# A change to a kernel

A Trainium2 kernel in raw Bass. Each change is traced through the code before it is run; then its result is given, and at the end why.

## The inputs

From the reference program:

~~~python
kernel_name = 'mk_flamingo_gated_d1_seqx_r8_be3f0d'
~~~

The reference program's inputs, by name, type and shape:

~~~text
x: float32 [128, 64, 128]
ctx_1024: float32 [128, 64, 128]
itok_BxS_8_8191: int32 [128, 64]
itok_BxS2_1_8191: int32 [128, 64]
mask_BxSxS2_if1: int32 [128, 64, 64]
g_xattn: float32 [1]
g_ffn: float32 [1]
L0_xattn_W_q: float32 [128, 128]
L0_xattn_W_k: float32 [128, 128]
L0_xattn_W_v: float32 [128, 128]
L0_xattn_W_o: float32 [128, 128]
L0_ffn_gamma: float32 [128]
L0_ffn_beta: float32 [128]
L0_ffn_w_q: float32 [2048, 128]
L0_ffn_keys: float32 [8, 32, 2, 128]
L0_ffn_key_in: float32 [1024, 128]
L0_ffn_key_out: float32 [1024, 128]
~~~

## The kernel

This version passes the check below. Parts that the changes do not touch are left out, as marked.

~~~python
import concourse.bass as bass
from concourse import mybir
from contextlib import ExitStack
import numpy as np
F32 = mybir.dt.float32
BF16 = mybir.dt.bfloat16
F16 = mybir.dt.float16
I32 = mybir.dt.int32
U16 = mybir.dt.uint16
ALU = mybir.AluOpType
ACT = mybir.ActivationFunctionType
AX = mybir.AxisListType
P = 128
B, S, D = 128, 64, 128
T = B * S // P
H, HD = 16, 8
HG = H // 4
HP = H // 2
FH, NK, K8 = 8, 32, 8
LO = NK * NK // P
QROWS, KROWS = 9, 6
ROWS = QROWS + KROWS
G4 = 4
PAIRS = [(a, b) for a in range(K8) for b in range(K8) if (a + 1) * (b + 1) <= K8]
NC = len(PAIRS)
BLOCKS = [(0, slice(0, 1), slice(0, 8)), (8, slice(1, 2), slice(0, 4)), (12, slice(2, 4), slice(0, 2)),
          (16, slice(4, 8), slice(0, 1))]
HALF = P // 2
Q32 = P // 4
MASKED = -1.0e30
EPS = 1e-5
W_SCALE = 2.0 ** 14
W2_SCALE = 2.0 ** 11
QK_SCALE = 2.0 ** 4
SCORE = QK_SCALE ** 2
SLOPES = [float(np.float32((2.0 ** (-8.0 / H)) ** i)) for i in range(1, H + 1)]
def bf16_parts(v):
    out, rest = [], np.asarray(v, np.float32)
    for _ in range(3):
        top = (rest.view(np.uint32) & np.uint32(0xFFFF0000)).view(np.float32)
        out.append(top)
        rest = rest - top
    return out
def shape_constants():
    s = bf16_parts(-np.asarray(SLOPES, np.float32) * np.float32(SCORE))
    slope_rows = np.stack([np.repeat(s[j], S) for _ in range(3) for j in range(3)])
    of_batch = np.zeros((KROWS, P), np.float32)
    of_batch[0:3, 0:S] = 1.0
    of_batch[3:6, S:P] = 1.0
    copy = (np.arange(P) // HD) % 4
    low = -np.stack([copy >= 2, copy % 2 == 1], 1).astype(np.float32)
    return np.ascontiguousarray(slope_rows, np.float32), of_batch, np.ascontiguousarray(low)
def wait(eng, sem, value):
    if not (isinstance(value, int) and value <= 0):
        eng.wait_ge(sem, value)
def steps(eng, body, n, lead=2, tail=2):
    for i in range(lead):
        body(i, i // 2, i % 2)
    with eng.Fori(lead // 2, (n - tail) // 2) as j:
        for par in range(2):
            body(2 * j + par, j, par)
    for i in range(n - tail, n):
        body(i, i // 2, i % 2)
class Chain:
    def __init__(self, eng, sem, start=0):
        self.eng, self.sem, self.base, self.n = eng, sem, start, 0
    def at(self, base):
        self.base, self.n = base, 0
    def add(self, ins):
        self.n += 1
        ins.then_inc(self.sem, 1)
    def settle(self, but=0):
        wait(self.eng, self.sem, self.base + self.n - but)
    def link(self, ins):
        self.add(ins)
        self.settle()
def rows(ap, count):
    s = list(ap.shape)
    return ap.unsqueeze(len(s)).broadcast_to(s + [count])
def gated_block(nc, x, ctx, qpos, kpos, mask, g_x, g_f, wq, wk, wv, wo, gamma, beta, w_ffn, keys,
                key_in, key_out, slope_rows, of_batch, low_rows, out):
    x_t = x.rearrange("(i c) s d -> (c s) i d", c=2)
    ctx_t = ctx.rearrange("(i c) s d -> i (c s) d", c=2)
    mask_t = mask.rearrange("(i c) q k -> (c q) i k", c=2)
    out_t = out.rearrange("(i c) s d -> (c s) i d", c=2)
    krows_d = nc.dram_tensor("krows_d", (B, 3, H * S), BF16, kind="Internal").ap()
    qrows_d = nc.dram_tensor("qrows_d", (B, 3, 3, S), BF16, kind="Internal").ap()
# ... lines 88 to 90 left out
    with es:
        def sb(name, shape, dt=F32):
            return es.enter_context(nc.sbuf_tensor(name, shape, dt))[:]
        def sem(name):
            return es.enter_context(nc.semaphore(name))
        X = sb("X", [P, T, D])
        ZT = sb("ZT", [P, T * P])
        idf = sb("idf", [P, P])
        idb = sb("idb", [P, P], BF16)
        idh = sb("idh", [P, P], F16)
        stats = sb("stats", [P, T, 6])
        lnt = sb("lnt", [P, 3, T])
        mean = sb("mean", [P, T])
        rstd = sb("rstd", [P, T])
        W2 = sb("W2", [P, 2 * FH * NK])
        kinT = sb("kinT", [P, LO, P])
# ... lines 107 to 110 left out
        A = sb("A", [P, 2, P, HALF], F16)
        WORDS = 24576
        AR = sb("AR", [P, WORDS])
        def carver(area, total, start=0):
            at = [start]
            def carve(shape, dt=F32):
                n = int(np.prod(shape[1:]))
                words = n if dt in (F32, I32) else (n + 1) // 2
                v = area[0:shape[0], at[0]:at[0] + words]
                at[0] += (words + 7) // 8 * 8
                assert at[0] <= total, at[0]
                if dt != F32:
                    v = v.bitcast(dt)
                if len(shape) > 2:
                    names = "abcd"[:len(shape) - 1]
                    v = v.rearrange(f"p ({' '.join(names)}) -> p {' '.join(names)}",
                                    **{c: shape[1 + q] for q, c in enumerate(names)})
                return v
# ... lines 129 to 145 left out
        E = carve([P, H, S])
        ET = carve([P, HP, P])
# ... lines 148 to 165 left out
        carve, at = carver(AR, WORDS)
        iota = carve([P, P, HALF], F16)
        iotaL = carve([P, LO, P], F16)
        hi16 = carve([P, T // 2, P], F16)
        lo16 = carve([P, T // 2, P], F16)
        w1 = carve([P, T // 2, P], F16)
        w2 = carve([P, T // 2, P], F16)
        shared = at[0]
        zb = [carve([P, 4, D]) for _ in range(2)]
        xs = [carve([P, P]) for _ in range(2)]
        sim = [carve([P, 2, FH, NK]) for _ in range(2)]
        s8 = [carve([P, 2, FH, K8]) for _ in range(2)]
        i8 = carve([P, 2, G4 * FH, K8], U16)
        i8f = carve([P, 2, G4 * FH, K8], F16)
        cand = [carve([P, FH, NC]) for _ in range(2)]
        ccode = carve([P, G4 * FH, NC], F16)
        val = carve([P, G4 * FH, K8])
        pk = carve([P, G4 * FH, K8], U16)
        planes = carve([P, NC, G4 * FH, K8], F16)
        wgt = carve([P, G4 * FH, K8])
        wnorm = carve([P, G4 * FH, K8])
        wsum = carve([P, G4 * FH])
        codeT = carve([P, 2, P], U16)
        codeHL = carve([P, 2, 2, P], U16)
        wRest = carve([P, 2, P])
        wFull = carve([P, 2, P])
        carve, at = carver(AR, WORDS, shared)
        Bm = [carve([P, 2, 2, LO, P], F16) for _ in range(2)]
        oh = carve([P, 2, LO, P], F16)
        GG = [carve([P, LO, 2, P]) for _ in range(2)]
        p2 = [carve([P, LO, 2, Q32]) for _ in range(2)]
        Pt = [carve([P, LO, 2, Q32]) for _ in range(2)]
        yb = [carve([P, 2, D]) for _ in range(2)]
        PS = es.enter_context(nc.psum_tensor("PS", [P, 8, 512], F32))[:]
        in_x, in_w, in_p, in_m = (sem("in_" + n) for n in "xwpm")
        ids, zeros, const_rows, prep = sem("ids"), sem("zeros"), sem("const_rows"), sem("prep")
        w_T, w_T_sb, w2_ps, w2_sb, gates_ok = (sem(n) for n in ("w_T", "w_T_sb", "w2_ps", "w2_sb", "gates_ok"))
        parts_ok, parts_out, std_in, std_out = (sem(n) for n in ("parts_ok", "parts_out", "std_in", "std_out"))
        ctx_in = [sem(f"ctx_in{n}") for n in range(2)]
        rows_in = [sem(f"rows_in{n}") for n in range(2)]
        xn_ready, in_T, in_T_sb = sem("xn_ready"), sem("in_T"), sem("in_T_sb")
        q_ps, k_ps, v_ps, q_hi, k_hi, q_sb, k_sb, v_sb = (
            sem(n) for n in ("q_ps", "k_ps", "v_ps", "q_hi", "k_hi", "q_sb", "k_sb", "v_sb"))
        mask_ok, shifted, probs = (sem(n) for n in ("mask_ok", "shifted", "probs"))
        e_T, e_T_sb, av_ok, attn_ok = (sem(n) for n in ("e_T", "e_T_sb", "av_ok", "attn_ok"))
        attn_T, attn_T_sb, wo_ok, x2_ok, stat_ok = (
            sem(n) for n in ("attn_T", "attn_T_sb", "wo_ok", "x2_ok", "stat_ok"))
        dve0, dve1, dve2 = (sem(f"dve{n}") for n in range(3))
        z_ok, z_T, z_sb, z_stat, bn_ok = (sem(n) for n in ("z_ok", "z_T", "z_sb", "z_stat", "bn_ok"))
        xs_ok, sim_ps, sim_sb = (sem(n) for n in ("xs_ok", "sim_ps", "sim_sb"))
        idx_ok, val_ok, ccode_ok, planes_ok, diff_ok, exp_ok, rsum_ok = (
            sem(n) for n in ("idx_ok", "val_ok", "ccode_ok", "planes_ok", "diff_ok", "exp_ok", "rsum_ok"))
        picks_ok, picks_T, picks_sb, split_ok, hl_ok, w_ok, rest_ok, oh_zero = (
            sem(n) for n in ("picks_ok", "picks_T", "picks_sb", "split_ok", "hl_ok", "w_ok", "rest_ok", "oh_zero"))
        iota_ok = sem("iota_ok")
        picks_hot = sem("picks_hot")
        a_ok, p_ps, p2_sb, pt_ok, g_ok = (sem(n) for n in ("a_ok", "p_ps", "p2_sb", "pt_ok", "g_ok"))
        o_ps, gel_sb, f_ps, y_ok = (sem(n) for n in ("o_ps", "gel_sb", "f_ps", "y_ok"))
        row_tile, poolc = sem("row_tile"), sem("poolc")
        oh_ok, lo_hot = sem("oh_ok"), sem("lo_hot")
        y_out = [sem(f"y_out{n}") for n in range(2)]
        def placed(gi, part):
            two = PS[:, 2 * (gi % 2):2 * (gi % 2) + 2, :].rearrange("p b n -> p (b n)")
            return two.rearrange("p (t a c l) -> p l a c t", a=2, c=2, l=LO)[:, :, :, part, :]
        block = es.enter_context(nc.Block())
        XPIECE = 8
        @block.sync
        def _(sp):
            sp.dma_start(posI[:, 0, :], qpos).then_inc(in_p, 16)
            sp.dma_start(posI[:, 1, :], kpos).then_inc(in_p, 16)
            sp.dma_start(srow_f, slope_rows).then_inc(in_p, 16)
            sp.dma_start(brow_f, of_batch).then_inc(in_p, 16)
            sp.dma_start(low, low_rows).then_inc(in_p, 16)
            for n, w in enumerate((wq, wk, wv, wo)):
                sp.dma_start(wnat[:, n, :], w).then_inc(in_w, 16)
            sp.dma_start(gates[:, 0:1], g_x.unsqueeze(0).broadcast_to([P, 1])).then_inc(in_w, 16)
            sp.dma_start(gates[:, 1:2], g_f.unsqueeze(0).broadcast_to([P, 1])).then_inc(in_w, 16)
            sp.dma_start(bn[:, 0:1], gamma.unsqueeze(1)).then_inc(in_w, 16)
            sp.dma_start(bn[:, 1:2], beta.unsqueeze(1)).then_inc(in_w, 16)
            sp.dma_start(wfn, w_ffn.rearrange("(m p) d -> p m d", p=P)).then_inc(in_w, 16)
            for a in range(2):
                sp.dma_start(keyn[:, a, :, :], keys[4 * a:4 * a + 4].rearrange("h k a d -> (h k) a d")).then_inc(in_w, 16)
            sp.dma_start(kinn, key_in.rearrange("(p l) d -> p l d", l=LO)).then_inc(in_w, 16)
            sp.dma_start(kout, key_out.rearrange("(p l) d -> p l d", l=LO)).then_inc(in_w, 16)
            for n in range(0, T, XPIECE):
                sp.dma_start(X[:, n:n + XPIECE, :], x_t[:, n:n + XPIECE, :]).then_inc(in_x, 16)
            sp.dma_start(maskI, mask_t).then_inc(in_m, 16)
            sp.wait_ge(parts_ok, 1)
            sp.dma_start(krows_d, kparts).then_inc(parts_out, 16)
            for b in range(3):
                sp.dma_start(qrows_d[:, :, b, :], qparts).then_inc(parts_out, 16)
            for par in range(2):
                sp.dma_start(lrow[par][QROWS:ROWS, :], brow_b).then_inc(const_rows, 16)
            sp.wait_ge(parts_out, 64)
            def load(i, j, par):
                wait(sp, in_T, i - 1)
                sp.dma_start(cb[par], ctx_t[i, :, :]).then_inc(ctx_in[par], 16)
                wait(sp, row_tile, 4 * i - 4)
                sp.dma_start(rrow[par][QROWS:ROWS, :], krows_t[i, :, :]).then_inc(rows_in[par], 16)
                sp.dma_start(lrow[par][0:QROWS, :].rearrange("r (c q) -> r c q", c=2), qrows_t[i, :, :, :]).then_inc(rows_in[par], 16)
            steps(sp, load, T)
            def store(p, j, par):
                wait(sp, y_ok, p + 1)
                sp.dma_start(out_t[:, bass.ds(2 * p, 2), :], yb[par]).then_inc(y_out[par], 16)
            steps(sp, store, T // 2)
            for par in range(2):
                sp.wait_ge(y_out[par], 16 * T // 4)
        @block.gpsimd
        def _(pool):
            pool.memset(idf, 0.0).then_inc(ids, 1)
            pool.memset(idb, 0.0).then_inc(ids, 1)
            pool.memset(idh, 0.0).then_inc(ids, 1)
            pool.wait_ge(ids, 3)
            for m in (idf, idb, idh):
                pool.affine_select(out=m, in_=m, compare_op=ALU.not_equal, fill=1.0, base=0,
                                   pattern=[[-1, P]], channel_multiplier=1).then_inc(ids, 1)
            for m in Vb:
                pool.memset(m, 0.0).then_inc(zeros, 1)
            pool.wait_ge(zeros, 2)
            for par in range(2):
# ... lines 286 to 294 left out
            def weight_rest(g):
                wait(pool, picks_sb, g + 1)
                pool.nop(nofuse=True)
                pool.tensor_tensor(wRest, wFull, w1[:, bass.ds(2 * g, 2), :], ALU.subtract).then_inc(rest_ok, 1)
            def candidates(g, first=False):
                if not first:
                    weight_rest(g - 1)
                wait(pool, idx_ok, G4 * g + G4)
                pool.nop(nofuse=True)
                pool.tensor_scalar(i8f[:, 0], i8[:, 0], float(NK), 1.0, ALU.mult, ALU.mult).then_inc(poolc, 1)
                pool.tensor_copy(i8f[:, 1], i8[:, 1]).then_inc(poolc, 1)
                wait(pool, poolc, 2 * g + 2)
# ... lines 307 to 319 left out
                for c, (a, b) in enumerate(PAIRS):
                    k0 = (a + 1) * (b + 1) - 1
                    last = pool.tensor_tensor(planes[:, c, :, k0:K8], planes[:, c, :, k0:K8],
                                              rows(ccode[:, :, c], K8 - k0), ALU.mult)
                last.then_inc(planes_ok, 1)
                wait(pool, rsum_ok, g + 1)
                wait(pool, picks_T, g)
                pool.tensor_tensor(wnorm, wgt, rows(wsum, K8), ALU.mult).then_inc(picks_ok, 1)
            candidates(0, first=True)
            candidates(1)
            with pool.Fori(2, T // G4) as g:
                candidates(g)
            weight_rest(T // G4 - 1)
# ... lines 333 to 337 left out
            def lo_hots(p, buf, q):
                wait(pool, oh_ok, p + 1)
                wait(pool, p_ps, 4 * p + 2 * q - 6)
                pool.nop(nofuse=True)
                toks = slice(HALF * q, HALF * q + HALF)
                for part, w in enumerate((w1, w2)):
                    last = pool.tensor_tensor(Bm[buf][:, :, part, :, toks], oh[:, :, :, toks],
                                              w[:, bass.ds(p, 1), toks].unsqueeze(1).broadcast_to([P, 2, LO, HALF]), ALU.mult)
                last.then_inc(lo_hot, 1)
            def weigh(p, par, gi):
                wait(pool, pt_ok, 4 * p + gi + 1)
                wait(pool, gel_sb, 4 * p + 4)
                g = GG[par][:, :, :, Q32 * gi:Q32 * gi + Q32]
                pool.tensor_tensor(g, g, Pt[gi % 2], ALU.mult).then_inc(g_ok, 1)
            lo_hots(0, 0, 0)
            lo_hots(0, 0, 1)
            def step(p, j, par):
                more = not (isinstance(p, int) and p == T // 2 - 1)
                weigh(p, par, 0)
                weigh(p, par, 1)
                if more:
                    lo_hots(p + 1, 1 - par, 0)
                weigh(p, par, 2)
                weigh(p, par, 3)
                if more:
                    lo_hots(p + 1, 1 - par, 1)
            steps(pool, step, T // 2)
        @block.scalar
        def _(act):
            act.wait_ge(in_w, 16 * 13)
            act.activation(gates[:, 2:4], gates[:, 0:2], ACT.Tanh).then_inc(gates_ok, 1)
            act.wait_ge(std_in, 1)
            act.activation(lnt[:, 2, :], lnt[:, 1, :], ACT.Sqrt).then_inc(std_out, 1)
            def inputs_out(i):
                wait(act, in_T, i + 1)
                wait(act, v_ps, i)
                act.activation(xT, PS[:, 0, 0:P], ACT.Copy)
                src = PS[:, 0, P:2 * P].rearrange("p (b k) -> p b k", b=2)
                act.activation(cT, src.unsqueeze(2).broadcast_to([P, 2, 2, S]), ACT.Copy).then_inc(in_T_sb, 1)
            def q_high(i):
                wait(act, q_ps, i + 1)
                wait(act, row_tile, 4 * i)
                act.activation(Qp.rearrange("p a b -> p (a b)"), PS[:, 1, :], ACT.Copy).then_inc(q_hi, 1)
            def k_high(i):
                wait(act, k_ps, i + 1)
                wait(act, row_tile, 4 * i)
                act.activation(Kp.rearrange("p a b -> p (a b)"), PS[:, 2, :], ACT.Copy).then_inc(k_hi, 1)
            def v_out(i, par):
                wait(act, v_ps, i + 1)
                wait(act, av_ok, i - 1)
                for h2 in range(2):
                    r = slice(64 * h2, 64 * h2 + 64)
                    src = PS[r, 0, 256:512].rearrange("p (b h a d) -> p b h a d", b=2, h=HP, a=2)
                    last = act.activation(Vb[par][r, :, :, h2, 0:HD], src[:, :, :, h2, :], ACT.Copy)
                last.then_inc(v_sb, 1)
# ... lines 393 to 395 left out
            act.wait_ge(zeros, 6)
            v_out(0, 0)
            inputs_out(1)
            Ef = E.rearrange("p h k -> p (h k)")
            ETf = ET.rearrange("p h k -> p (h k)")
            def step(i, j, par):
                last = isinstance(i, int) and i == T - 1
                if not last:
                    q_high(i + 1)
                for n in range(2):
                    wait(act, shifted, 2 * i + n + 1)
                    act.activation(Ef[:, 512 * n:512 * n + 512], Ef[:, 512 * n:512 * n + 512], ACT.Exp,
                                   scale=1.0 / SCORE).then_inc(probs, 1)
                    if n == 0 and not last:
                        k_high(i + 1)
                if not last:
                    v_out(i + 1, 1 - par)
                if not (isinstance(i, int) and i < 2):
                    attn_out(i - 2)
                wait(act, av_ok, i)
                for n in range(2):
                    wait(act, e_T, 2 * i + n + 1)
                    act.activation(ETf[:, 512 * n:512 * n + 512], PS[:, 5 + n, :], ACT.Copy).then_inc(e_T_sb, 1)
                if not (isinstance(i, int) and i >= T - 2):
                    inputs_out(i + 2)
            def attn_out(i):
                wait(act, attn_T, i + 1)
                wait(act, wo_ok, i)
                act.activation(aT, PS[:, 1, 0:P], ACT.Copy).then_inc(attn_T_sb, 1)
            steps(act, step, T, lead=4)
            attn_out(T - 2)
            attn_out(T - 1)
            act.wait_ge(std_in, 2)
            act.activation(lnt[:, 2, :], lnt[:, 1, :], ACT.Sqrt).then_inc(std_out, 1)
            def z_out(c, j, par):
                wait(act, z_T, c + 1)
                act.activation(ZT[:, bass.ds(c * 512, 512)], PS[:, par, :], ACT.Copy).then_inc(z_sb, 1)
            steps(act, z_out, T // 4)
            act.wait_ge(std_in, 3)
            act.activation(bn[:, 7:8], bn[:, 4:5], ACT.Sqrt).then_inc(std_out, 1)
            act.wait_ge(bn_ok, 1)
            act.wait_ge(z_sb, T // 4)
            def picks_out(g):
                wait(act, picks_T, g + 1)
                wait(act, split_ok, g)
                wait(act, rest_ok, g)
                act.activation(codeT.rearrange("p a b -> p (a b)"), PS[:, 2, 0:256], ACT.Copy)
                weights = PS[:, 2, 256:512].rearrange("p (a b) -> p a b", a=2)
                act.activation(w1[:, bass.ds(2 * g, 2), :], weights, ACT.Copy, scale=W_SCALE)
                act.activation(wFull, weights, ACT.Copy, scale=W_SCALE).then_inc(picks_sb, 1)
            def lists_out(g):
                wait(act, split_ok, g + 1)
                act.activation(hi16[:, bass.ds(2 * g, 2), :], codeHL[:, 0], ACT.Copy)
                act.activation(lo16[:, bass.ds(2 * g, 2), :], codeHL[:, 1], ACT.Copy).then_inc(hl_ok, 1)
                wait(act, rest_ok, g + 1)
                act.activation(w2[:, bass.ds(2 * g, 2), :], wRest, ACT.Copy, scale=W2_SCALE).then_inc(w_ok, 1)
            def normed(i, par):
                wait(act, sim_ps, i - 1)
                act.activation(xs[par], ZT[:, bass.ds(i * P, P)], ACT.Identity, bias=bn[:, 6:7],
                               scale=bn[:, 5:6]).then_inc(xs_ok, 1)
            normed(0, 0)
            def exponentials(g):
                wait(act, diff_ok, g + 1)
                act.activation(wgt, wgt, ACT.Exp).then_inc(exp_ok, 1)
            def select(g, first=False, second=False, last=False):
                for k in range(G4):
                    i = G4 * g + k
                    if not (last and k == G4 - 1):
                        normed(i + 1, (k + 1) % 2)
                    wait(act, sim_ps, i + 1)
# ... lines 466 to 475 left out
            select(1, second=True)
            with act.Fori(2, T // G4 - 1) as g:
                select(g)
            select(T // G4 - 1, last=True)
# ... lines 480 to 483 left out
            def second_part(p, gi):
                n = 4 * p + gi
                wait(act, p_ps, n + 1)
                wait(act, pt_ok, n - 1)
                act.activation(p2[gi % 2], placed(gi, 1),
                               ACT.Copy, scale=1.0 / W2_SCALE).then_inc(p2_sb, 1)
            def gelu(p, par, k):
                m = 4 * p + k
                wait(act, o_ps, m + 1)
                wait(act, f_ps, p - 1)
                act.activation(GG[par][:, 2 * k:2 * k + 2].rearrange("p l h t -> p (l h t)"), PS[:, 4 + k % 2, :],
                               ACT.Gelu).then_inc(gel_sb, 1)
# ... lines 496 to 499 left out
            def step2(p, j, par):
                second_part(p, 2)
                second_part(p, 3)
                if not (isinstance(p, int) and p == T // 2 - 1):
                    for k in range(4):
                        gelu(p + 1, 1 - par, k)
                    second_part(p + 1, 0)
                    second_part(p + 1, 1)
            steps(act, step2, T // 2)
        @block.tensor
        def _(pe):
            pe.wait_ge(ids, 6)
            pe.wait_ge(in_w, 16 * 13)
            for n in range(4):
                last = pe.transpose(PS[:, 0, n * P:n * P + P], wnat[:, n, :], idf)
# ... lines 515 to 530 left out
            def inputs_T(i, j, par):
                wait(pe, xn_ready, i + 1)
                wait(pe, ctx_in[par], 16 * (j + 1))
                wait(pe, v_sb, i)
                pe.transpose(PS[:, 0, 0:P], xnb[par], idf)
                pe.transpose(PS[:, 0, P:2 * P], cb[par], idf).then_inc(in_T, 1)
# ... lines 537 to 553 left out
            def scores(i, j, par):
# ... lines 555 to 565 left out
                for k, r4 in enumerate((0, 2, 1, 3)):
# ... lines 567 to 569 left out
                    for g in range(HG):
                        c = (4 * (r4 % 2) + g) * S
                        for b in range(2):
                            last = pe.matmul(PS[64 * b:64 * b + 64, 3 + n, c:c + S],
                                             Qp[r, g, 64 * b:64 * b + 64], Kp[r, g, 64 * b:64 * b + 64],
                                             start=False, stop=(k >= 2 and g == HG - 1), skip_group_check=True)
                    last.then_inc(row_tile, 1)
            def probs_T(i):
                for n in range(2):
                    wait(pe, probs, 2 * i + n + 1)
                    wait(pe, e_T_sb, 2 * i + n - 1)
                    for c in range(4):
                        p = 4 * n + c
                        last = pe.transpose(PS[:, 5 + n, c * P:c * P + P],
                                            E[:, 2 * p:2 * p + 2, :].rearrange("p h k -> p (h k)"), idf)
                    last.then_inc(e_T, 1)
            def values(i, par):
                wait(pe, e_T_sb, 2 * i + 2)
                wait(pe, v_sb, i + 1)
                wait(pe, attn_ok, i)
                for p in range(HP):
                    for b in range(2):
                        last = pe.matmul(PS[64 * b:64 * b + 64, 7, 18 * p:18 * p + 18], ET[:, p, 64 * b:64 * b + 64],
                                         Vb[par][:, b, p].rearrange("p a d -> p (a d)"), start=True, stop=True)
                last.then_inc(av_ok, 1)
            def attn_turn(i):
                wait(pe, attn_ok, i + 1)
                wait(pe, attn_T_sb, i)
                wait(pe, q_sb, min(i + 4, T) if isinstance(i, int) else i + 4)
                pe.transpose(PS[:, 1, 0:P], attn.rearrange("p h d -> p (h d)"), idf).then_inc(attn_T, 1)
            def attn_wo(i):
                wait(pe, attn_T_sb, i + 1)
                wait(pe, x2_ok, i)
                wait(pe, k_sb, min(i + 4, T) if isinstance(i, int) else i + 4)
                pe.matmul(PS[:, 2, 0:P], aT, WoT, start=True, stop=True).then_inc(wo_ok, 1)
            inputs_T(0, 0, 0)
            project(0)
            inputs_T(1, 0, 1)
            def step(i, j, par):
                scores(i, j, par)
                if not (isinstance(i, int) and i == T - 1):
                    project(i + 1)
                if not (isinstance(i, int) and i == 0):
                    values(i - 1, 1 - par)
                if not (isinstance(i, int) and i < 2):
                    attn_turn(i - 2)
                probs_T(i)
                if not (isinstance(i, int) and i < 2):
                    attn_wo(i - 2)
                if not (isinstance(i, int) and i >= T - 2):
                    inputs_T(i + 2, j + 1, par)
            steps(pe, step, T, lead=4)
            values(T - 1, 1)
            attn_turn(T - 2)
            attn_wo(T - 2)
            attn_turn(T - 1)
            attn_wo(T - 1)
            pe.wait_ge(x2_ok, T)
            def z_turn(c, j, par):
                wait(pe, z_ok, c + 1)
                wait(pe, z_sb, c - 1)
                for k in range(4):
                    last = pe.transpose(PS[:, par, k * P:k * P + P], zb[par][:, k, :], idf)
                last.then_inc(z_T, 1)
            steps(pe, z_turn, T // 4)
            pe.wait_ge(z_sb, T // 4)
            pe.wait_ge(z_stat, T // 4)
            def picks_turn(g):
                wait(pe, picks_sb, g)
                wait(pe, planes_ok, g + 1)
                for q in range(2):
                    cols = slice(16 * q, 16 * q + 16)
                    for c in range(NC):
                        pe.matmul(PS[:, 2, q * P:q * P + P], planes[:, c, cols, :].rearrange("p a b -> p (a b)"), idh,
                                  start=(c == 0), stop=(c == NC - 1))
                wait(pe, picks_ok, g + 1)
                for q in range(2):
                    cols = slice(16 * q, 16 * q + 16)
                    last = pe.transpose(PS[:, 2, 256 + q * P:256 + q * P + P],
                                        wnorm[:, cols, :].rearrange("p a b -> p (a b)"), idf)
                last.then_inc(picks_T, 1)
            def sims(g, first=False):
                for k in range(G4):
                    i = G4 * g + k
                    wait(pe, xs_ok, i + 1)
                    wait(pe, sim_sb, i - 1)
                    pe.matmul(PS[:, k % 2, :], xs[k % 2], W2, start=True, stop=True).then_inc(sim_ps, 1)
                    if k == 3 and not first:
                        picks_turn(g - 1)
            sims(0, first=True)
            sims(1)
            with pe.Fori(2, T // G4) as g:
                sims(g)
            picks_turn(T // G4 - 1)
            pe.wait_ge(picks_sb, T // G4)
            def expert_in(p, par, k):
                m = 4 * p + k
                wait(pe, gel_sb, m - 1)
                for n in range(2):
                    last = pe.matmul(PS[:, 4 + k % 2, n * 256:n * 256 + 256], kinT[:, 2 * k + n, :],
                                     ZT[:, bass.ds(p * 256, 256)], start=True, stop=True)
                last.then_inc(o_ps, 1)
            def place(p, par, gi):
                q = gi // 2
                n = 4 * p + gi
                wait(pe, a_ok, 2 * p + q + 1)
                wait(pe, lo_hot, 2 * p + q + 1)
                wait(pe, pt_ok, n - 1)
                for t in range(Q32):
                    last = pe.matmul(PS[:, 2 * (gi % 2) + t // 16, 32 * (t % 16):32 * (t % 16) + 32],
                                     A[:, q, :, Q32 * (gi % 2) + t], Bm[par][:, :, :, :, Q32 * gi + t],
                                     start=True, stop=True)
                last.then_inc(p_ps, 1)
            def expert_out(p, par):
                wait(pe, g_ok, 4 * p + 4)
                wait(pe, y_ok, p)
                for half in range(2):
                    for l in range(LO):
                        last = pe.matmul(PS[:, 6, half * P:half * P + P], GG[par][:, l, half, :], kout[:, l, :],
                                         start=(l == 0), stop=(l == LO - 1))
                last.then_inc(f_ps, 1)
# ... lines 691 to 694 left out
            def step2(p, j, par):
                place(p, par, 2)
                place(p, par, 3)
                if not (isinstance(p, int) and p == 0):
                    expert_out(p - 1, 1 - par)
                if not (isinstance(p, int) and p == T // 2 - 1):
                    for k in range(4):
                        expert_in(p + 1, 1 - par, k)
                    place(p + 1, 1 - par, 0)
                    place(p + 1, 1 - par, 1)
# ... lines 705 to 707 left out
        def _(dve):
            ch = Chain(dve, dve0)
            def layernorm_scale(which, done):
                me, m2e, mo, m2o = (stats[:, :, n] for n in (1, 2, 4, 5))
                ch.add(dve.tensor_tensor(mean, me, mo, ALU.add))
                ch.add(dve.tensor_tensor(lnt[:, 0, :], me, mo, ALU.subtract))
                ch.add(dve.tensor_tensor(lnt[:, 1, :], m2e, m2o, ALU.add))
                ch.settle()
                ch.add(dve.tensor_scalar(mean, mean, 0.5, None, ALU.mult))
                ch.add(dve.tensor_tensor(lnt[:, 0, :], lnt[:, 0, :], lnt[:, 0, :], ALU.mult))
                ch.add(dve.tensor_scalar(lnt[:, 1, :], lnt[:, 1, :], 1.0 / D, EPS, ALU.mult, ALU.add))
                ch.settle()
                dve.scalar_tensor_tensor(lnt[:, 1, :], lnt[:, 0, :], 0.25, lnt[:, 1, :], ALU.mult, ALU.add).then_inc(std_in, 1)
                dve.wait_ge(std_out, done)
                ch.link(dve.reciprocal(rstd, lnt[:, 2, :]))
            dve.wait_ge(in_p, 80)
            ch.link(dve.tensor_copy(posF, posI))
            for h in range(H):
                ch.add(dve.tensor_scalar(kbias[:, h, :], posF[:, 1, :], SLOPES[h] * SCORE, None, ALU.mult))
            for par in range(2):
                ch.add(dve.tensor_copy(rrow[par][0:QROWS, :], srow_f))
            ch.add(dve.tensor_copy(brow_b, brow_f))
            ch.settle()
            kf = kbias.rearrange("p h k -> p (h k)")
            for n in range(3):
                ch.add(dve.tensor_copy(kparts[:, n, :], kf))
                ch.add(dve.tensor_copy(qparts[:, n, :], posF[:, 0, :]))
                ch.settle()
                if n < 2:
                    ch.add(dve.tensor_tensor(kf, kf, kparts[:, n, :], ALU.subtract))
                    ch.add(dve.tensor_tensor(posF[:, 0, :], posF[:, 0, :], qparts[:, n, :], ALU.subtract))
                    ch.settle()
            dve.sem_inc(parts_ok, 1)
            dve.wait_ge(zeros, 6)
            dve.wait_ge(w_T, 1)
            for n, (w, scale) in enumerate(((WqT, QK_SCALE / float(np.sqrt(HD))), (WkT, QK_SCALE))):
                for copy in range(4):
                    dve.tensor_scalar(w[:, :, :, copy, :], PS[:, 0, n * P:n * P + P].rearrange("p (r g d) -> p g r d", g=HG, r=4),
                                      scale, None, ALU.mult)
            dve.tensor_copy(WvT, PS[:, 0, 2 * P:3 * P])
            dve.tensor_copy(WoT, PS[:, 0, 3 * P:4 * P]).then_inc(w_T_sb, 1)
            dve.wait_ge(w_T, 2)
            dve.tensor_copy(keyT.rearrange("p a b k -> p (a b k)"), PS[:, 1, :]).then_inc(w_T_sb, 1)
            dve.wait_ge(w_T, 3)
            dve.tensor_copy(kinT.rearrange("p a b -> p (a b)"), PS[:, 2:4, :].rearrange("p a b -> p (a b)")).then_inc(w_T_sb, 1)
            dve.wait_ge(gates_ok, 1)
            ch.add(dve.tensor_scalar(gates[:, 3:4], gates[:, 3:4], 1.0 / W_SCALE, None, ALU.mult))
            dve.wait_ge(w2_ps, 1)
            dve.tensor_copy(W2, PS[:, 4, :]).then_inc(w2_sb, 1)
            dve.wait_ge(in_x, 16 * T // XPIECE)
            with dve.Fori(0, T // 2) as j:
                for par in range(2):
                    dve.bn_stats(stats[:, bass.ds(2 * j + par, 1), :], X[:, bass.ds(2 * j + par, 1), :]).then_inc(stat_ok, 1)
            dve.wait_ge(stat_ok, T)
            layernorm_scale(0, 1)
            dve.wait_ge(in_m, 16)
            def normalise(i, par):
                wait(dve, in_T, i - 1)
                dve.tensor_scalar(xnb[par].unsqueeze(1), X[:, bass.ds(i, 1), :], mean[:, bass.ds(i, 1)], rstd[:, bass.ds(i, 1)],
                                  ALU.subtract, ALU.mult).then_inc(xn_ready, 1)
            def mask_term(i, par):
                wait(dve, row_tile, 4 * i - 4)
                dve.tensor_scalar(mb[par].unsqueeze(1), maskI[:, bass.ds(i, 1), :], 0.0, MASKED, ALU.is_equal,
                                  ALU.mult).then_inc(mask_ok, 1)
            def q_low(i):
                wait(dve, q_hi, i + 1)
                dve.scalar_tensor_tensor(Qp.rearrange("p a b -> p (a b)"), Qp.rearrange("p a b -> p (a b)"), low[:, 0:1],
                                         PS[:, 1, :], ALU.mult, ALU.add).then_inc(q_sb, 1)
            def k_low(i):
                wait(dve, k_hi, i + 1)
                dve.scalar_tensor_tensor(Kp.rearrange("p a b -> p (a b)"), Kp.rearrange("p a b -> p (a b)"), low[:, 1:2],
                                         PS[:, 2, :], ALU.mult, ALU.add).then_inc(k_sb, 1)
            def residual(i):
                wait(dve, wo_ok, i + 1)
                xi = X[:, bass.ds(i, 1), :]
                dve.scalar_tensor_tensor(xi, PS[:, 2, 0:P].unsqueeze(1), gates[:, 2:3], xi, ALU.mult,
                                         ALU.add).then_inc(x2_ok, 1)
                wait(dve, x2_ok, i + 1)
                dve.bn_stats(stats[:, bass.ds(i, 1), :], xi).then_inc(stat_ok, 1)
            normalise(0, 0)
            normalise(1, 1)
            mask_term(0, 0)
            q_low(0)
            k_low(0)
            LINKS = 3
            link1 = Chain(dve, dve1)
            def step(i, j, par):
                link1.at(0 if isinstance(i, int) and i == 0 else LINKS * i - 2)
                wait(dve, row_tile, 4 * i + 4)
                s = PS[:, 3:5, :].rearrange("p b (h k) -> p (b h) k", k=S)
                link1.add(dve.tensor_reduce(smax, s, AX.X, ALU.max))
                if not (isinstance(i, int) and i == T - 1):
                    mask_term(i + 1, 1 - par)
                link1.settle()
                wait(dve, e_T, 2 * i)
                for n in range(2):
                    hs = slice(8 * n, 8 * n + 8)
                    dve.tensor_tensor(E[:, hs, :], s[:, hs, :], rows(smax[:, hs], S), ALU.subtract).then_inc(shifted, 1)
                if not (isinstance(i, int) and i == T - 1):
                    q_low(i + 1)
                    k_low(i + 1)
                if not (isinstance(i, int) and i >= T - 2):
                    normalise(i + 2, par)
                if not (isinstance(i, int) and i == 0):
                    attended(i - 1)
                    assert link1.n == LINKS
                if not (isinstance(i, int) and i < 2):
                    residual(i - 2)
            def attended(i):
                wait(dve, av_ok, i + 1)
                o = PS[:, 7, 0:144].rearrange("p (h e) -> p h e", e=HD + 1)
                link1.link(dve.tensor_scalar(den, o[:, :, HD], 1.0, None, ALU.add))
                link1.link(dve.reciprocal(den, den))
                wait(dve, attn_T, i)
                dve.tensor_tensor(attn, o[:, :, 0:HD], rows(den, HD), ALU.mult).then_inc(attn_ok, 1)
            steps(dve, step, T, lead=4)
            link1.at(LINKS * T - 2)
            attended(T - 1)
            residual(T - 2)
            residual(T - 1)
            dve.wait_ge(stat_ok, 2 * T)
            layernorm_scale(1, 2)
            def normalise2(c, par):
                wait(dve, z_T, c - 1)
                for k in range(4):
                    i = 4 * c + k
                    last = dve.tensor_scalar(zb[par][:, k:k + 1, :], X[:, bass.ds(i, 1), :], mean[:, bass.ds(i, 1)],
                                             rstd[:, bass.ds(i, 1)], ALU.subtract, ALU.mult)
                last.then_inc(z_ok, 1)
            normalise2(0, 0)
            def step1b(c, j, par):
                if not (isinstance(c, int) and c == T // 4 - 1):
                    normalise2(c + 1, 1 - par)
                wait(dve, z_sb, c + 1)
                dve.bn_stats(stats[:, bass.ds(c, 1), :], ZT[:, bass.ds(c * 512, 512)]).then_inc(z_stat, 1)
            steps(dve, step1b, T // 4)
            dve.wait_ge(z_stat, T // 4)
            ch.link(dve.bn_aggr(bn[:, 2:4], stats[:, 0:T // 4, :].rearrange("p a b -> p (a b)")))
            dve.tensor_scalar(bn[:, 4:5], bn[:, 3:4], EPS, None, ALU.add).then_inc(std_in, 1)
            dve.wait_ge(std_out, 3)
            ch.link(dve.reciprocal(bn[:, 4:5], bn[:, 7:8]))
            ch.link(dve.tensor_tensor(bn[:, 5:6], bn[:, 4:5], bn[:, 0:1], ALU.mult))
            ch.link(dve.tensor_tensor(bn[:, 7:8], bn[:, 5:6], bn[:, 2:3], ALU.mult))
            dve.tensor_tensor(bn[:, 6:7], bn[:, 1:2], bn[:, 7:8], ALU.subtract).then_inc(bn_ok, 1)
            dve.wait_ge(iota_ok, 3)
            link2 = Chain(dve, dve2)
            def split(g):
                wait(dve, picks_sb, g + 1)
                wait(dve, hl_ok, g)
                dve.tensor_scalar(codeHL[:, 0], codeT, 3, None, ALU.logical_shift_right)
                dve.tensor_scalar(codeHL[:, 1], codeT, LO - 1, None, ALU.bitwise_and).then_inc(split_ok, 1)
            def pick(k):
                for h in range(FH):
                    last = dve.max_index(pk[:, k * FH + h, :], val[:, k * FH + h, :], cand[k % 2][:, h])
                link2.add(last)
            def decode(g):
                wait(dve, picks_T, g)
                link2.settle()
                for c, (a, b) in enumerate(PAIRS):
                    k0 = (a + 1) * (b + 1) - 1
                    last = dve.tensor_scalar(planes[:, c, :, k0:K8], pk[:, :, k0:K8], float(c), None, ALU.is_equal)
                last.then_inc(picks_hot, 1)
                wait(dve, exp_ok, g + 1)
                wait(dve, picks_ok, g)
                link2.add(dve.tensor_reduce(wsum, wgt, AX.X, ALU.add))
            def select(g, first=False):
                for k in range(G4):
# ... lines 875 to 881 left out
                    link2.add(last)
                    if not (first and k == 0):
                        link2.settle(but=1)
                        dve.nop(nofuse=True)
# ... lines 886 to 901 left out
                    last.then_inc(idx_ok, 1)
                    if k == 0 and not first:
                        decode(g - 1)
                    link2.settle()
# ... lines 906 to 911 left out
                    if k == G4 - 1:
                        link2.settle()
                        dve.sem_inc(val_ok, 1)
                    if k == 0 and not first:
                        dve.reciprocal(wsum, wsum).then_inc(rsum_ok, 1)
                    if k == 3 and not first:
                        split(g - 1)
            EACH = 4 * G4 + 1
# ... lines 920 to 923 left out
            select(1)
            with dve.Fori(2, T // G4) as g:
                link2.at(g * EACH - 2)
                select(g)
# ... lines 928 to 937 left out
            def hi_hots(p, q):
                wait(dve, p_ps, 4 * p + 2 * q - 2)
                src = hi16[:, bass.ds(p, 1), HALF * q:HALF * q + HALF]
                for n in range(2):
                    v = slice(64 * n, 64 * n + 64)
                    last = dve.tensor_tensor(A[:, q, v, :], src.broadcast_to([P, 64, HALF]), iota[:, v, :], ALU.is_equal)
                last.then_inc(a_ok, 1)
            def joined(p, gi):
                n = 4 * p + gi
                wait(dve, p2_sb, n + 1)
                wait(dve, g_ok, n - 1)
                dve.tensor_tensor(Pt[gi % 2], placed(gi, 0), p2[gi % 2], ALU.add).then_inc(pt_ok, 1)
            def finish(p, j, par):
                wait(dve, f_ps, p + 1)
                wait(dve, y_out[par], 16 * j)
                dve.scalar_tensor_tensor(yb[par], PS[:, 6, 0:256].rearrange("p (a d) -> p a d", a=2), gates[:, 3:4],
                                         X[:, bass.ds(2 * p, 2), :], ALU.mult, ALU.add).then_inc(y_ok, 1)
            def lo_ones(p):
                wait(dve, lo_hot, 2 * p)
                for half in range(2):
                    r = slice(64 * half, 64 * half + 64)
                    last = dve.tensor_tensor(oh[r, half], lo16[r, bass.ds(p, 1), :].broadcast_to([64, LO, P]), iotaL[r],
                                             ALU.is_equal)
                last.then_inc(oh_ok, 1)
# ... lines 962 to 964 left out
            def step2(p, j, par):
                more = not (isinstance(p, int) and p == T // 2 - 1)
                joined(p, 0)
                joined(p, 1)
# ... lines 969 to 972 left out
                joined(p, 3)
                if not (isinstance(p, int) and p == 0):
                    finish(p - 1, j if par else j - 1, 1 - par)
                if more:
# ... lines 977 to 979 left out
_INS = ["x", "ctx_1024", "itok_BxS_8_8191", "itok_BxS2_1_8191", "mask_BxSxS2_if1", "g_xattn", "g_ffn", "L0_xattn_W_q",
        "L0_xattn_W_k", "L0_xattn_W_v", "L0_xattn_W_o", "L0_ffn_gamma", "L0_ffn_beta", "L0_ffn_w_q", "L0_ffn_keys",
        "L0_ffn_key_in", "L0_ffn_key_out"]
def kernel(**inputs):
    import concourse.bacc as bacc
    from concourse.bass_utils import run_bass_kernel_spmd
    nc = bacc.Bacc("TRN2", target_bir_lowering=False, num_devices=1)
    arrays, args = {}, []
    given = [(n, inputs[n]) for n in _INS] + list(zip(("slope_rows", "of_batch", "low_rows"), shape_constants()))
    for name, a in given:
        a = np.ascontiguousarray(a)
        arrays[f"in_{name}"] = a
        args.append(nc.dram_tensor(f"in_{name}", a.shape, mybir.dt.from_np(a.dtype), kind="ExternalInput").ap())
    args.append(nc.dram_tensor("out_0", (B, S, D), F32, kind="ExternalOutput").ap())
# ... lines 994 to 997 left out
~~~

## The check

Each version is built for the chip and then run in the instruction-level simulator with its race detector on. The run must end, and the outputs must be finite and agree with the reference within bounds. A version can fail by a data race, a semaphore race, a deadlock, NaN or inf, wrong values, a read of memory that it has not written, or a refusal by the build. The simulator fills memory that was never written with NaN and refuses most reads of bytes that still belong to an earlier tile.

## Change 1, to the kernel above

~~~diff
--- before.py
+++ after.py
@@ -752,12 +752,11 @@
             dve.tensor_copy(kinT.rearrange("p a b -> p (a b)"), PS[:, 2:4, :].rearrange("p a b -> p (a b)")).then_inc(w_T_sb, 1)
             dve.wait_ge(gates_ok, 1)
             ch.add(dve.tensor_scalar(gates[:, 3:4], gates[:, 3:4], 1.0 / W_SCALE, None, ALU.mult))
+            for i in range(T):
+                dve.wait_ge(in_x, 16 * (i // XPIECE + 1))
+                dve.bn_stats(stats[:, i:i + 1, :], X[:, i:i + 1, :]).then_inc(stat_ok, 1)
             dve.wait_ge(w2_ps, 1)
             dve.tensor_copy(W2, PS[:, 4, :]).then_inc(w2_sb, 1)
-            dve.wait_ge(in_x, 16 * T // XPIECE)
-            with dve.Fori(0, T // 2) as j:
-                for par in range(2):
-                    dve.bn_stats(stats[:, bass.ds(2 * j + par, 1), :], X[:, bass.ds(2 * j + par, 1), :]).then_inc(stat_ok, 1)
             dve.wait_ge(stat_ok, T)
             layernorm_scale(0, 1)
             dve.wait_ge(in_m, 16)
~~~

### Trace

1. The diff has one file region, two edits.
   - Added after the `gates[:, 3:4]` scaling and before `dve.wait_ge(w2_ps, 1)`: an unrolled loop over `range(T)`. Each trip waits on `in_x`, then runs `bn_stats` from `X[:, i:i + 1, :]` into `stats[:, i:i + 1, :]`, incrementing `stat_ok`.
   - Removed after the `W2` copy: `dve.wait_ge(in_x, 16 * T // XPIECE)` and the `Fori(0, T // 2)` loop with the same 64 `bn_stats`.

2. Sizes. T = 128 * 64 / 128 = 64 and XPIECE = 8, so `for n in range(0, T, XPIECE)` issues 8 DMAs. Each adds 16 to `in_x`, for a total of 128. The removed wait asked for 16 * 64 // 8 = 128, the full total. The new thresholds are 16 for i = 0..7, 32 for i = 8..15, 80 for i = 32..39 and 128 for i = 56..63.

3. Do the counts end right? `stat_ok` gets 64 increments from the loop, and `dve.wait_ge(stat_ok, T)` asks for 64. The later `stat_ok` use, `2 * T` after the residuals, still adds up to 128. Slices `i:i + 1` give the same shapes as `bass.ds(2 * j + par, 1)`, [128, 1, 128] into [128, 1, 6]. Operands are SBUF on VectorE, as before.

4. Could moving the work ahead of `w2_ps` deadlock? The X DMAs are issued by `sp` after the `in_p` and `in_w` loads, with no wait before them in the sync block. `parts_ok` is waited for only after the X and mask loads, and its `sem_inc` comes earlier on the vector queue. The `W2` copy merely comes later. The tensor engine's preparation lines are left out, but nothing the X loads need depends on `w2_sb`. No cycle is visible.

5. Neighbours on the vector queue. `gates[:, 3:4]` is not touched by the statistics, and its `ch` increment is settled inside `layernorm_scale`. `kinT` and `W2` are different tensors from `X` and `stats`. `stats` is read first in `layernorm_scale(0, 1)`, after `stat_ok` reaches 64. Nothing is lost here.

6. What does `in_x >= 16` prove at i = 0? The sync lines issue all 8 DMAs back to back:
   `sp.dma_start(X[:, n:n + XPIECE, :], x_t[:, n:n + XPIECE, :]).then_inc(in_x, 16)`
   No wait stands between them, so eight transfers are in flight on one semaphore. The Trainium skill's DMA page states that each of up to 16 SDMA engines posts its own +1, that the engines finish independently, and that completion is not FIFO per issuing engine. It warns that with two DMAs in flight on one semaphore, an intermediate multiple of 16 can be filled by the later DMA's early completions.

7. A concrete run. X pieces span 128 partitions, so k = 16. Suppose engines 0..14 finish piece 0, giving 15, and engine 0 finishes piece 1, giving 16. The wait for 16 passes, while engine 15's share of piece 0 (partitions 92..95 and 124..127) is still unwritten. `bn_stats` at i = 0 reads `X[:, 0:1, :]` on all 128 partitions, those included.

8. Middle trip: i = 32 waits for 80. Five DMAs completing supply it, but so can 4 complete ones, 15 engines of piece 4 and one engine of piece 5. Different sets of increments meet the wait. Last trips: i = 56 waits for 128, the sum of every increment, so only that threshold is sound. The seven thresholds 16 to 112 are ambiguous.

9. Does anything else order these reads? Besides the vector engine's own `dve0` waits, the earlier vector waits are `in_p` 80, `zeros`, `w_T` and `gates_ok`. `w_T` and `gates_ok` imply `in_w` at 16 * 13, which covers DMAs issued before X only. None implies an X piece. Issue order on the sync queue is not completion order.

10. Are other streams in this kernel waited for partially in the same way? `in_p` is waited for at 80 (5 DMAs), `in_w` at 208 (13), `parts_out` at 64 (4): all full totals. `ctx_in` and `y_out` are split by parity. The kernel elsewhere keeps the ambiguous form out.

11. Ranking. Step 6 gives a wait on `in_x` that increments of different DMAs can meet, present at the very first added line, independent of actual timing. The unordered read of X in step 7 is its consequence. Wrong values or NaN would need an unlucky landing order. The forecast is a semaphore race at the first partial wait on `in_x`.

Verdict before the run: it fails with a semaphore race (chance of passing: 8 in 100).

### Result

The version failed with a semaphore race.

~~~text
SemaphoreRace: DVE (I-3551) waits for semaphore $100 in_x >= 16, which can be met by SP (I-70) (incremented it to 16) and also by SP (I-77) (incremented it to 128): on hardware the wait may pass after either.
~~~

## Trying a fix

Step 6 of the trace found this fault. I-70 and I-77 are the first and last of the eight X loads, 16 and 128 being their running totals; DVE I-3551 is the wait at i = 0. Each piece therefore needs its own semaphore, which also mends the thresholds 32 to 112.

~~~diff
--- before.py
+++ after.py
@@ -198,5 +198,7 @@
         yb = [carve([P, 2, D]) for _ in range(2)]
         PS = es.enter_context(nc.psum_tensor("PS", [P, 8, 512], F32))[:]
-        in_x, in_w, in_p, in_m = (sem("in_" + n) for n in "xwpm")
+        XPIECE = 8
+        in_x = [sem(f"in_x{n}") for n in range(T // XPIECE)]
+        in_w, in_p, in_m = (sem("in_" + n) for n in "wpm")
         ids, zeros, const_rows, prep = sem("ids"), sem("zeros"), sem("const_rows"), sem("prep")
         w_T, w_T_sb, w2_ps, w2_sb, gates_ok = (sem(n) for n in ("w_T", "w_T_sb", "w2_ps", "w2_sb", "gates_ok"))
@@ -229,5 +231,4 @@
             return two.rearrange("p (t a c l) -> p l a c t", a=2, c=2, l=LO)[:, :, :, part, :]
         block = es.enter_context(nc.Block())
-        XPIECE = 8
         @block.sync
         def _(sp):
@@ -249,5 +250,5 @@
             sp.dma_start(kout, key_out.rearrange("(p l) d -> p l d", l=LO)).then_inc(in_w, 16)
             for n in range(0, T, XPIECE):
-                sp.dma_start(X[:, n:n + XPIECE, :], x_t[:, n:n + XPIECE, :]).then_inc(in_x, 16)
+                sp.dma_start(X[:, n:n + XPIECE, :], x_t[:, n:n + XPIECE, :]).then_inc(in_x[n // XPIECE], 16)
             sp.dma_start(maskI, mask_t).then_inc(in_m, 16)
             sp.wait_ge(parts_ok, 1)
@@ -754,5 +755,5 @@
             ch.add(dve.tensor_scalar(gates[:, 3:4], gates[:, 3:4], 1.0 / W_SCALE, None, ALU.mult))
             for i in range(T):
-                dve.wait_ge(in_x, 16 * (i // XPIECE + 1))
+                dve.wait_ge(in_x[i // XPIECE], 16)
                 dve.bn_stats(stats[:, i:i + 1, :], X[:, i:i + 1, :]).then_inc(stat_ok, 1)
             dve.wait_ge(w2_ps, 1)
~~~

Each semaphore now gets one DMA's 16, so a wait for 16 proves that the piece it guards has landed, and after i = 56 all of X has. Seven more semaphores bring the printed list from 87 to 94, below the 256 on the core, of which some are reserved. The remaining risks are a left-out line that uses in_x, likely none, and a second fault that the first one hid; the counts of stat_ok and dve0 are unchanged. Chance of passing: 93 in 100.

The patched version passed the check.

The run confirms that one semaphore per piece removes the race and that no second fault was behind it, though the patched version was not run on a chip. The patch cures the fault: each wait for 16 now needs one load's whole increment. It gives up seven more semaphores and nothing of the change, since the statistics still start piece by piece ahead of `dve.wait_ge(w2_ps, 1)`. The forecast allowed for a left-out use of `in_x`; the pass shows none that breaks.

## Why change 1 failed

The deciding rule is in the Trainium skill's DMA page: completion is not FIFO per issuing engine, and loads in flight on one semaphore can fill each other's count. Before the change, the wait for `16 * T // XPIECE` asked for the sum of all eight loads, which was sound. By the same page a chip would be exposed too: `bn_stats` could read partitions of X that had not landed. Such a stale read was not run.

The trace in hindsight. The forecast was right. Step 6 decided it, with step 8 showing that only the threshold of 128 is sound; the counts in both hold. Step 10 overreaches with "The kernel elsewhere keeps the ambiguous form out": the printed full waits for `in_p` (80), `in_w` (208) and `parts_out` (64) hold, but the waits on `rows_in` and `const_rows` are not printed, so that sentence was a guess. Step 4 leaves the tensor engine's preparation lines unseen; the patched version keeps the statistics ahead of the `w2_ps` wait and ran to the end, so that order does not deadlock. The first result settles that the checker rejects the first partial wait; whether stale data would appear stays not run.

To carry over. When one wait for the full total of several DMAs in flight on one semaphore is split into waits for partial totals, check that each threshold can be reached only by the increments of the loads it is meant to prove. An increment that the wait does not count is safe when it is ordered after the wait or after the increments that the wait counts. Where neither order holds, give each group of loads that is waited for together its own semaphore, or add such an order.
